# A change to a kernel

A Trainium2 kernel in Tile for eight cores. Each change is traced through the code before it is run; then its result is given, and at the end why.

## The inputs

From the reference program:

~~~python
kernel_name = 'mk_decoder_postln_d1_seqx_r8_f6d164'
~~~

The reference program's inputs, by name, type and shape, before any split over the cores:

~~~text
x: bfloat16 [64, 64, 128]
ctx_1024: bfloat16 [64, 64, 128]
L0_attn_Wqkv: bfloat16 [128, 384]
L0_attn_Wout: bfloat16 [128, 128]
L0_xattn_Wq: bfloat16 [128, 1024]
L0_xattn_bq: bfloat16 [1024]
L0_xattn_Wk: bfloat16 [128, 1024]
L0_xattn_bk: bfloat16 [1024]
L0_xattn_Wv: bfloat16 [128, 1024]
L0_xattn_bv: bfloat16 [1024]
L0_xattn_Wu: bfloat16 [1024, 128]
L0_xattn_bu: bfloat16 [128]
L0_ffn_Wg: bfloat16 [128, 8]
L0_ffn_Ws1: bfloat16 [128, 256]
L0_ffn_Ws3: bfloat16 [128, 256]
L0_ffn_Ws2: bfloat16 [256, 128]
L0_ffn_We1: bfloat16 [8, 128, 256]
L0_ffn_We3: bfloat16 [8, 128, 256]
L0_ffn_We2: bfloat16 [8, 256, 128]
~~~

## The kernel

This version passes the check below.

~~~python
import math
import numpy as np
import ml_dtypes
from concourse import mybir
ACT = mybir.ActivationFunctionType
ALU = mybir.AluOpType
F32 = mybir.dt.float32
BF16 = mybir.dt.bfloat16
F16 = mybir.dt.float16
U32 = mybir.dt.uint32
_MESH = ("core_a", "core_b", "hbm")
_R8 = math.sqrt(8.0)
def input_shard_spec():
    return {"x": (_MESH, None, None), "ctx_1024": (_MESH, None, None)}
def _tables():
    bf = ml_dtypes.bfloat16
    slopes = np.array([2.0 ** (-0.5 * (h + 1)) for h in range(16)], dtype=np.float32)
    k = np.arange(64)[:, None]
    q = np.arange(64)[None, :]
    ab = np.zeros((2, 64, 8, 64), dtype=np.float32)
    for h in range(16):
        ab[h % 2, :, h // 2, :] = np.where(k <= q, _R8 * slopes[h] * (k - q), -65504.0)
    ab = ab.reshape(128, 512).astype(np.float16)
    head = np.arange(128) // 8
    t = np.zeros((128, 142), dtype=np.float32)
    t[:, 0:128] = np.eye(128)
    for p in range(128):
        t[p, 128 + head[p] % 4] = 1.0
        t[p, 132 + (head[p] // 4) % 2] = 1.0
    t[:, 134:142] = np.arange(8)
    return t.astype(bf), ab
def kernel(tc, ins, outs):
    nc = tc.nc
    out = outs[0][:, :, :]
    ins = {k: v[(slice(None),) * len(v.shape)] for k, v in ins.items()}
    x, ctx = ins["x"], ins["ctx_1024"]
    t_id, t_ab = _tables()
    d_id = nc.inline_tensor(t_id, name="tab_id")
    d_ab = nc.inline_tensor(t_ab, name="tab_ab")
    with (
        tc.sbuf_pool(name="const", bufs=1) as cp,
        tc.sbuf_pool(name="act", bufs=1) as ap_,
        tc.sbuf_pool(name="wk", bufs=4) as wk,
        tc.sbuf_pool(name="coll", bufs=1) as xp,
        tc.psum_pool(name="ps", bufs=8) as ps,
    ):
        def bank(shape, name, dt=F32):
            return ps.tile(shape, dt, name=name, tag="s")
        xt = cp.tile([128, 4, 128], BF16, name="xt")
        ct = cp.tile([128, 4, 128], BF16, name="ct")
        cid = cp.tile([128, 142], BF16, name="cid")
        abias = cp.tile([128, 2, 2, 2, 64], F16, name="abias")
        wqkv = cp.tile([128, 384], BF16, name="wqkv")
        wout = cp.tile([128, 128], BF16, name="wout")
        xwq = cp.tile([128, 1024], BF16, name="xwq")
        xwk = cp.tile([128, 1024], BF16, name="xwk")
        xwv = cp.tile([128, 1024], BF16, name="xwv")
        wu = cp.tile([128, 4, 2, 128], BF16, name="wu")
        brow = cp.tile([9, 128], BF16, name="brow")
        bvrow = cp.tile([16, 64], BF16, name="bvrow")
        wg = cp.tile([128, 8], BF16, name="wg")
        w1 = cp.tile([128, 9, 256], BF16, name="w1")
        w3 = cp.tile([128, 9, 256], BF16, name="w3")
        w2 = cp.tile([128, 9, 2, 128], BF16, name="w2")
        ld = nc.sync
        ld.dma_start(out=xt[:], in_=x.flatten_outer_dims().rearrange("(n p) d -> p n d", p=128))
        nc.scalar.dma_start(out=cid[:], in_=d_id[:, :])
        ld.dma_start(out=wqkv[:], in_=ins["L0_attn_Wqkv"][:, :])
        nc.scalar.dma_start(out=abias[:].rearrange("p a b c q -> p (a b c q)"), in_=d_ab[:, :])
        ld.dma_start(out=ct[:], in_=ctx.flatten_outer_dims().rearrange("(n p) d -> p n d", p=128))
        ld.dma_start(out=xwk[:], in_=ins["L0_xattn_Wk"][:, :])
        ld.dma_start(out=xwv[:], in_=ins["L0_xattn_Wv"][:, :])
        ld.dma_start(out=wout[:], in_=ins["L0_attn_Wout"][:, :])
        ld.dma_start(out=brow[0:8, :], in_=ins["L0_xattn_bq"].rearrange("(r p) -> r p", p=128))
        ld.dma_start(out=brow[8:9, :], in_=ins["L0_xattn_bu"].unsqueeze(0))
        ld.dma_start(out=xwq[:], in_=ins["L0_xattn_Wq"][:, :])
        ld.dma_start(out=wg[:], in_=ins["L0_ffn_Wg"][:, :])
        ld.dma_start(out=bvrow[:], in_=ins["L0_xattn_bv"].rearrange("(r p) -> r p", p=64))
        wu5 = ins["L0_xattn_Wu"].rearrange("(j pp h2 dv) m -> pp dv j h2 m", j=4, pp=2, h2=2)
        for pp in range(2):
            for h2 in range(2):
                ld.dma_start(out=wu[pp * 64 : pp * 64 + 64, :, h2, :], in_=wu5[pp, :, :, h2, :])
        ld.dma_start(out=w1[:, 0, :], in_=ins["L0_ffn_Ws1"][:, :])
        ld.dma_start(out=w3[:, 0, :], in_=ins["L0_ffn_Ws3"][:, :])
        ld.dma_start(out=w2[:, 0], in_=ins["L0_ffn_Ws2"].rearrange("(c f) d -> f c d", f=128))
        ld.dma_start(out=w1[:, 1:9, :], in_=ins["L0_ffn_We1"].rearrange("e d f -> d e f"))
        ld.dma_start(out=w3[:, 1:9, :], in_=ins["L0_ffn_We3"].rearrange("e d f -> d e f"))
        ld.dma_start(out=w2[:, 1:9], in_=ins["L0_ffn_We2"].rearrange("e (c f) d -> f e c d", f=128))
        ident = cid[:, 0:128]
        vblk = cp.tile([128, 8, 8, 18], F16, name="vblk")
        nc.vector.memset(vblk[:], 0.0)
        mhalf = cp.tile([128, 1], F32, name="mhalf")
        nc.gpsimd.memset(mhalf[:], -0.5)
        ones1 = cp.tile([1, 128], F16, name="ones1")
        nc.gpsimd.memset(ones1[:], 1.0)
        onesq = cp.tile([128, 128], BF16, name="onesq")
        nc.gpsimd.memset(onesq[:], 1.0)
        nc.gpsimd.memset(vblk[0:64, :, :, 8:9], 1.0)
        nc.gpsimd.memset(vblk[64:128, :, :, 17:18], 1.0)
        xv = cp.tile([128, 4, 16, 65], F16, name="xv")
        nc.gpsimd.memset(xv[:, :, :, 64:65], 1.0)
        cst = cp.tile([128, 14], F32, name="cst")
        nc.vector.tensor_copy(cst[:], cid[:, 128:142])
        idx = cp.tile([128, 136], F16, name="idx")
        nc.gpsimd.tensor_copy(idx[:, 0:128], ident)
        idh = idx[:, 0:128]
        def transpose4(src, name, dt, idn, cpy):
            dst = ap_.tile([128, 512], dt, name=name)
            pt = bank([128, 512], "pt", dt)
            for n in range(4):
                nc.tensor.transpose(pt[:, n * 128 : n * 128 + 128], src[:, n, :], idn)
            cpy(dst[:], pt[:])
            return dst
        xT = transpose4(xt, "xT", BF16, ident, nc.vector.tensor_copy)
        pk = bank([128, 512], "pk")
        nc.tensor.matmul(pk[:], lhsT=wqkv[:, 128:256], rhs=xT[:], start=True, stop=True)
        pq = bank([128, 512], "pq")
        nc.tensor.matmul(pq[:], lhsT=wqkv[:, 0:128], rhs=xT[:], start=True, stop=True)
        ks = ap_.tile([128, 8, 64], F16, name="ks")
        nc.vector.tensor_copy(ks[:].rearrange("p b k -> p (b k)"), pk[:])
        kexp = ap_.tile([128, 8, 4, 64], F16, name="kexp")
        qexp = ap_.tile([128, 2, 512], F16, name="qexp")
        for j in range(2):
            nc.scalar.activation(qexp[:, j, :], pq[:], ACT.Copy, scale=cst[:, 4 + j : 5 + j])
        for j in range(4):
            nc.vector.tensor_scalar(kexp[:, :, j, :], ks[:], cst[:, j : j + 1], None, ALU.mult)
        xdup = ap_.tile([128, 8, 2, 64], BF16, name="xdup")
        for u in range(2):
            nc.gpsimd.tensor_copy(xdup[:, :, u, :], xT[:].rearrange("p (b k) -> p b k", b=8))
        cT = transpose4(ct, "cT", BF16, ident, nc.vector.tensor_copy)
        for hb in range(2):
            pv = bank([128, 4, 128], "pv")
            for b in range(4):
                nc.tensor.matmul(
                    pv[:, b, :],
                    lhsT=xdup[:, 4 * hb + b].rearrange("p u k -> p (u k)"),
                    rhs=wqkv[:, 256:384],
                    start=True,
                    stop=True,
                )
            for h2 in range(2):
                sl = slice(h2 * 64, h2 * 64 + 64)
                cpy = nc.vector.tensor_copy if h2 else nc.scalar.copy
                cpy(
                    vblk[sl, 4 * hb : 4 * hb + 4, :, h2 * 9 : h2 * 9 + 8],
                    pv[sl].rearrange("p b (r u d) -> p b r u d", r=8, u=2)[:, :, :, h2, :],
                )
        def ln_stats(r):
            st = wk.tile([128, 6], F32, name="st")
            nc.vector.bn_stats(st[:], r)
            mv = wk.tile([128, 2], F32, name="mv")
            nc.vector.bn_aggr(mv[:], st[:])
            ve = wk.tile([128, 1], F32, name="ve")
            nc.gpsimd.tensor_scalar(ve[:], mv[:, 1:2], 1e-5, None, ALU.add)
            rs = wk.tile([128, 1], F32, name="rs")
            nc.gpsimd.tensor_tensor(rs[:], ve[:], mhalf[:], ALU.pow)
            return mv, rs
        def ln_apply(dst, r, mv, rs):
            nc.vector.tensor_scalar(dst, r, mv[:, 0:1], rs[:], ALU.subtract, ALU.mult)
        x1T = ap_.tile([128, 512], F16, name="x1T")
        def self_attn(n):
            pT = wk.tile([128, 2, 2, 4, 64], F16, name="pT")
            for G in range(2):
                rows = slice(64 * G, 64 * G + 64)
                sc = bank([128, 2, 4, 64], "sc")
                for u in range(2):
                    b = 2 * n + u
                    for j in range(2):
                        for hh in range(2):
                            nc.tensor.matmul(
                                sc[:, u, 2 * j + hh, :],
                                lhsT=kexp[rows, b, 2 * hh : 2 * hh + 2, :].rearrange("p a k -> p (a k)"),
                                rhs=qexp[rows, j, b * 64 : b * 64 + 64],
                                start=u == 0 and j == 0 and hh == 0,
                                stop=False,
                                skip_group_check=True,
                            )
                nc.tensor.matmul(
                    sc[:].rearrange("p u r q -> p u (r q)"),
                    lhsT=idh,
                    rhs=abias[:, G].rearrange("p j h q -> p (j h q)").unsqueeze(1).to_broadcast([128, 2, 256]),
                    start=False,
                    stop=True,
                    skip_group_check=True,
                )
                nc.scalar.activation(pT[:, G], sc[:], ACT.Exp, scale=1.0 / _R8)
            po = bank([128, 16, 9], "po")
            for u in range(2):
                for p in range(8):
                    nc.tensor.matmul(
                        po[u * 64 : u * 64 + 64, 2 * p : 2 * p + 2, :].rearrange("q h d -> q (h d)"),
                        lhsT=pT[:, p // 4, u, p % 4, :],
                        rhs=vblk[:, 2 * n + u, p, :],
                        start=True,
                        stop=True,
                    )
            rc = wk.tile([128, 16, 1], F32, name="rc")
            nc.vector.reciprocal(rc[:], po[:, :, 8:9])
            on = wk.tile([128, 16, 8], F16, name="on")
            nc.vector.tensor_tensor(on[:], po[:, :, 0:8], rc[:].to_broadcast([128, 16, 8]), ALU.mult)
            poT = bank([128, 128], "poT", F16)
            nc.tensor.transpose(poT[:], on[:].rearrange("p h d -> p (h d)"), idh)
            oT = wk.tile([128, 128], F16, name="oT")
            nc.vector.tensor_copy(oT[:], poT[:])
            pr = bank([128, 128], "pr")
            nc.tensor.matmul(pr[:], lhsT=xT[:, n * 128 : n * 128 + 128], rhs=ident, start=True, stop=False)
            nc.tensor.matmul(pr[:], lhsT=oT[:], rhs=wout[:], start=False, stop=True)
            mv, rs = ln_stats(pr[:])
            x1 = wk.tile([128, 128], F16, name="x1")
            ln_apply(x1[:], pr[:], mv, rs)
            pt = bank([128, 128], "pt1", F16)
            nc.tensor.transpose(pt[:], x1[:], idh)
            nc.vector.tensor_copy(x1T[:, n * 128 : n * 128 + 128], pt[:])
        kT = ap_.tile([128, 8, 512], F16, name="kT")
        def kproj(p):
            pk2 = bank([128, 512], "pk2")
            nc.tensor.matmul(pk2[:], lhsT=xwk[:, p * 128 : p * 128 + 128], rhs=cT[:], start=True, stop=True)
            (nc.vector.tensor_copy if p % 4 == 3 else nc.scalar.copy)(kT[:, p, :], pk2[:])
        def vproj(n):
            for c in range(2):
                pv2 = bank([128, 512], "pv2")
                nc.tensor.matmul(
                    pv2[:], lhsT=cT[:, n * 128 : n * 128 + 128], rhs=xwv[:, c * 512 : c * 512 + 512], start=True, stop=True
                )
                (nc.vector.tensor_copy if c else nc.scalar.copy)(
                    xv[:, n, 8 * c : 8 * c + 8, 0:64], pv2[:].rearrange("p (h d) -> p h d", h=8)
                )
        bcol = cp.tile([128, 9], F32, name="bcol")
        wux = cp.tile([128, 8, 136], F16, name="wux")
        crow = cp.tile([1, 136], F16, name="crow")
        sgb = cp.tile([128, 8], F32, name="sgb")
        def consts():
            pb = bank([128, 9], "pb", BF16)
            nc.tensor.transpose(pb[:], brow[:], ident[0:9, 0:9])
            nc.vector.tensor_copy(bcol[:], pb[:])
        def consts2():
            buT = cp.tile([128, 1], F16, name="buT")
            nc.vector.tensor_copy(buT[:], bcol[:, 8:9])
            nc.gpsimd.tensor_copy(idx[:, 128:136], wg[:])
            psg = bank([128, 8], "psg")
            nc.tensor.matmul(psg[:], lhsT=onesq[:], rhs=wg[:], start=True, stop=True)
            nc.vector.tensor_copy(sgb[:], psg[:])
            bvT = cp.tile([128, 8], F16, name="bvT")
            for pp in range(2):
                pb2 = bank([128, 16], "pb2", BF16)
                nc.tensor.transpose(pb2[pp * 64 : pp * 64 + 64, :], bvrow[:], ident[0:16, 0:16])
                sl = slice(pp * 64, pp * 64 + 64)
                nc.vector.tensor_copy(
                    bvT[sl, :].rearrange("p (j h) -> p j h", j=4),
                    pb2[sl].rearrange("p (j a h) -> p j a h", j=4, a=2)[:, :, pp, :],
                )
            wuT = ap_.tile([128, 8, 128], BF16, name="wuT")
            wu8 = wu[:].rearrange("p j h m -> p (j h) m")
            for c in range(2):
                pw = bank([128, 4, 128], "pwT", BF16)
                for i in range(4):
                    nc.tensor.transpose(pw[:, i, :], wu8[:, 4 * c + i, :], ident)
                nc.vector.tensor_copy(wuT[:, 4 * c : 4 * c + 4, :], pw[:])
            nc.gpsimd.tensor_copy(wux[:, :, 0:128], wu8)
            pwg = bank([128, 8, 8], "pwg")
            for i in range(8):
                nc.tensor.matmul(pwg[:, i, :], lhsT=wuT[:, i, :], rhs=wg[:], start=True, stop=True)
            nc.vector.tensor_copy(wux[:, :, 128:136], pwg[:])
            pc = bank([1, 136], "pc")
            for i in range(8):
                nc.tensor.matmul(pc[:], lhsT=bvT[:, i : i + 1], rhs=wux[:, i, :], start=i == 0, stop=False)
            nc.tensor.matmul(pc[:], lhsT=buT[:], rhs=idx[:], start=False, stop=True)
            nc.vector.tensor_copy(crow[:], pc[:])
        qT = ap_.tile([128, 8, 512], F16, name="qT")
        def qproj(hf):
            ht = slice(hf * 256, hf * 256 + 256)
            for pp in range(4):
                pq2 = bank([128, 2, 256], "pq2")
                for k in range(2):
                    p = 2 * pp + k
                    nc.tensor.matmul(
                        pq2[:, k, :], lhsT=xwq[:, p * 128 : p * 128 + 128], rhs=x1T[:, ht], start=True, stop=True
                    )
                if pp == 3:
                    nc.vector.tensor_tensor(
                        qT[:, 2 * pp : 2 * pp + 2, ht],
                        pq2[:],
                        bcol[:, 2 * pp : 2 * pp + 2].unsqueeze(2).to_broadcast([128, 2, 256]),
                        ALU.add,
                    )
                else:
                    for k in range(2):
                        p = 2 * pp + k
                        nc.scalar.activation(qT[:, p, ht], pq2[:, k, :], ACT.Identity, bias=bcol[:, p : p + 1])
        x2 = ap_.tile([128, 4, 128], F16, name="x2")
        x2T = ap_.tile([128, 512], F16, name="x2T")
        ges = [wk.tile([128, 2, 8], F32, name=f"ge{h}") for h in range(2)]
        gate_exps = []
        def x_attn(n):
            pT = wk.tile([128, 2, 8, 64], F16, name="pT2")
            scs = [bank([128, 8, 64], "sc2") for _ in range(2)]
            for p in range(8):
                for u in range(2):
                    for h2 in range(2):
                        hs = slice(h2 * 64, h2 * 64 + 64)
                        ts = slice((2 * n + u) * 64, (2 * n + u) * 64 + 64)
                        nc.tensor.matmul(
                            scs[h2][u * 64 : u * 64 + 64, p, :], lhsT=kT[hs, p, ts], rhs=qT[hs, p, ts], start=True, stop=True
                        )
            for h2 in range(2):
                nc.scalar.activation(pT[:, h2], scs[h2][:], ACT.Exp, scale=0.125)
            oT = wk.tile([128, 4, 2, 2, 64], F16, name="oT2")
            for u in range(2):
                us = slice(u * 64, u * 64 + 64)
                on = wk.tile([128, 8, 64], F16, name="on2")
                for c in range(2):
                    po = bank([128, 4, 65], "po2")
                    for pi in range(4):
                        p = 4 * c + pi
                        for h2 in range(2):
                            nc.tensor.matmul(
                                po[h2 * 64 : h2 * 64 + 64, pi, :],
                                lhsT=pT[us, h2, p, :],
                                rhs=xv[us, n, 2 * p + h2, :],
                                start=True,
                                stop=True,
                            )
                    rc = wk.tile([128, 4, 1], F32, name="rc2")
                    nc.vector.reciprocal(rc[:], po[:, :, 64:65])
                    nc.vector.tensor_tensor(
                        on[:, 4 * c : 4 * c + 4, :], po[:, :, 0:64], rc[:].to_broadcast([128, 4, 64]), ALU.mult
                    )
                pt = bank([128, 512], "pt2", F16)
                for j in range(4):
                    nc.tensor.transpose(
                        pt[:, j * 128 : j * 128 + 128], on[:, 2 * j : 2 * j + 2, :].rearrange("p a d -> p (a d)"), idh
                    )
                nc.scalar.copy(oT[:, :, :, u, :], pt[:].rearrange("p (j h q) -> p j h q", j=4, h=2))
            pr = bank([128, 136], "pr2")
            nc.tensor.matmul(pr[:], lhsT=x1T[:, n * 128 : n * 128 + 128], rhs=idx[:], start=True, stop=False)
            nc.tensor.matmul(pr[:], lhsT=ones1[:], rhs=crow[:], start=False, stop=False)
            for i in range(8):
                nc.tensor.matmul(
                    pr[:],
                    lhsT=oT[:, i // 2, i % 2].rearrange("p u q -> p (u q)"),
                    rhs=wux[:, i, :],
                    start=False,
                    stop=i == 7,
                )
            mv, rs = ln_stats(pr[:, 0:128])
            t8 = wk.tile([128, 8], F32, name="t8")
            nc.vector.scalar_tensor_tensor(t8[:], sgb[:], mv[:, 0:1], pr[:, 128:136], ALU.mult, ALU.subtract)
            ge = ges[n // 2]
            gate_exps.append(nc.scalar.activation(ge[:, n % 2, :], t8[:], ACT.Exp, scale=rs[:]))
            ln_apply(x2[:, n, :], pr[:, 0:128], mv, rs)
            pt = bank([128, 128], "pt3", F16)
            nc.tensor.transpose(pt[:], x2[:, n, :], idh)
            nc.vector.tensor_copy(x2T[:, n * 128 : n * 128 + 128], pt[:])
        iota = cst[:, 6:14]
        wts = []
        def gates(hf):
            ge = ges[hf]
            g1 = wk.tile([128, 2, 8], F32, name="g1")
            nc.vector.tensor_scalar(g1[:], ge[:], 1.0, None, ALU.add)
            gt = wk.tile([128, 2, 8], F32, name="gt")
            nc.vector.reciprocal(gt[:], g1[:])
            m8 = wk.tile([128, 2, 8], F32, name="m8")
            i8 = wk.tile([128, 2, 8], U32, name="i8")
            for t in range(2):
                nc.vector.max(m8[:, t, :], gt[:, t, :])
                nc.vector.max_index(i8[:, t, :], m8[:, t, :], gt[:, t, :])
            sm = wk.tile([128, 2, 1], F32, name="sm")
            nc.vector.tensor_tensor(sm[:], m8[:, :, 0:1], m8[:, :, 1:2], ALU.add)
            rm = wk.tile([128, 2, 1], F32, name="rm")
            nc.vector.reciprocal(rm[:], sm[:])
            vn = wk.tile([128, 2, 2], F32, name="vn")
            nc.vector.scalar_tensor_tensor(
                vn[:], m8[:, :, 0:2], 1.0 / 3.0, rm[:].to_broadcast([128, 2, 2]), ALU.mult, ALU.mult
            )
            eq = wk.tile([128, 2, 2, 8], F32, name="eq")
            nc.vector.tensor_tensor(
                eq[:],
                iota.unsqueeze(1).unsqueeze(1).to_broadcast([128, 2, 2, 8]),
                i8[:, :, 0:2].unsqueeze(3).to_broadcast([128, 2, 2, 8]),
                ALU.is_equal,
            )
            nc.vector.tensor_tensor(eq[:], eq[:], vn[:].unsqueeze(3).to_broadcast([128, 2, 2, 8]), ALU.mult)
            wt = wk.tile([128, 2, 8], F16, name="wt")
            nc.vector.tensor_tensor(wt[:], eq[:, :, 0, :], eq[:, :, 1, :], ALU.add)
            wts.append(wt)
        xs = ap_.tile([128, 2, 8, 256], F16, name="xs")
        def weigh(hf):
            ht = slice(hf * 256, hf * 256 + 256)
            for e2 in range(4):
                pw = bank([128, 2, 256], "pw")
                for k in range(2):
                    for t in range(2):
                        nc.tensor.matmul(
                            pw[:, k, t * 128 : t * 128 + 128],
                            lhsT=wts[hf][:, t, 2 * e2 + k : 2 * e2 + k + 1].to_broadcast([128, 128]),
                            rhs=idh,
                            start=True,
                            stop=True,
                        )
                wb = wk.tile([128, 2, 256], F16, name="wb")
                nc.scalar.copy(wb[:], pw[:])
                nc.vector.tensor_tensor(
                    xs[:, hf, 2 * e2 : 2 * e2 + 2, :], wb[:], x2T[:, ht].unsqueeze(1).to_broadcast([128, 2, 256]), ALU.mult
                )
        mine = xp.tile([128, 2, 256], BF16, name="mine")
        every = xp.tile([128, 2, 8, 256], BF16, name="every")
        def ffn(hf):
            ht = slice(hf * 256, hf * 256 + 256)
            py = bank([128, 2, 128], "py")
            for t in range(2):
                nc.tensor.matmul(
                    py[:, t, :],
                    lhsT=x2T[:, hf * 256 + t * 128 : hf * 256 + t * 128 + 128],
                    rhs=idh,
                    start=t == 0,
                    stop=False,
                    skip_group_check=True,
                )
            for e in range(9):
                pa = bank([128, 512], "pa")
                for c in range(2):
                    nc.tensor.matmul(
                        pa[:, c * 256 : c * 256 + 256],
                        lhsT=w1[:, e, c * 128 : c * 128 + 128],
                        rhs=x2T[:, ht],
                        start=True,
                        stop=True,
                    )
                pb = bank([128, 512], "pbb")
                rb = x2T[:, ht] if e == 0 else xs[:, hf, e - 1, :]
                for c in range(2):
                    nc.tensor.matmul(
                        pb[:, c * 256 : c * 256 + 256], lhsT=w3[:, e, c * 128 : c * 128 + 128], rhs=rb, start=True, stop=True
                    )
                sl = wk.tile([128, 512], BF16, name="sl")
                ins_ = nc.scalar.activation(sl[:], pa[:], ACT.Silu)
                silus.append(ins_)
                hh = wk.tile([128, 2, 256], BF16, name="hh")
                hv = hh[:].rearrange("p c t -> p (c t)")
                if e == 0:
                    nc.vector.scalar_tensor_tensor(hv, pb[:], 1.0 / 3.0, sl[:], ALU.mult, ALU.mult)
                else:
                    nc.vector.tensor_tensor(hv, pb[:], sl[:], ALU.mult)
                for c in range(2):
                    for t in range(2):
                        nc.tensor.matmul(
                            py[:, t, :],
                            lhsT=hh[:, c, t * 128 : t * 128 + 128],
                            rhs=w2[:, e, c, :],
                            start=False,
                            stop=e == 8 and c == 1,
                            skip_group_check=True,
                        )
            for t in range(2):
                mv, rs = ln_stats(py[:, t, :])
                ln_apply(mine[:, hf, t * 128 : t * 128 + 128], py[:, t, :], mv, rs)
        silus = []
        for p in range(2):
            kproj(p)
        self_attn(0)
        consts()
        self_attn(1)
        for p in range(2, 8):
            kproj(p)
        vproj(0)
        vproj(1)
        self_attn(2)
        self_attn(3)
        qproj(0)
        consts2()
        x_attn(0)
        x_attn(1)
        vproj(2)
        vproj(3)
        qproj(1)
        x_attn(2)
        x_attn(3)
        gates(0)
        gates(1)
        weigh(0)
        weigh(1)
        of = out.flatten_outer_dims().rearrange("(r f n p) d -> f p r n d", p=128, f=2, n=2)
        with tc.collective(replica_groups=[list(range(8))], shared_outs=[every[:]], sems=2) as cc:
            for hf in range(2):
                ffn(hf)
                inc = cc.remote_dma_broadcast_einops(
                    every[:, hf], mine[:, hf], remote_sem=cc.sems[hf], repeat="R p f -> S p R f"
                )
                cc.wait_inc(cc.sems[hf], inc, acquire=[every[:, hf]])
                for n, eng in enumerate((nc.sync, nc.scalar)):
                    eng.dma_start(out=of[hf, :, :, n, :], in_=every[:, hf, :, n * 128 : n * 128 + 128])
        for g in gate_exps:
            pass
~~~

## The check

Each version is built for the chip and then run in the instruction-level simulator with its race detector on. The run must end, and the outputs must be finite and agree with the reference within bounds. A version can fail by a data race, a semaphore race, a deadlock, NaN or inf, wrong values, a read of memory that it has not written, or a refusal by the build. The simulator fills memory that was never written with NaN and refuses most reads of bytes that still belong to an earlier tile. Tile gives a tile its slot at its first write; tiles of one tag take their slots in the order in which the code first writes them, while other ready work may be reordered; a deadlock over slots is found when the kernel is built.

## Change 1, to the kernel above

~~~diff
--- before.py
+++ after.py
@@ -158,7 +158,10 @@
         def ln_apply(dst, r, mv, rs):
             nc.vector.tensor_scalar(dst, r, mv[:, 0:1], rs[:], ALU.subtract, ALU.mult)
         x1T = ap_.tile([128, 512], F16, name="x1T")
+        done = set()
         def self_attn(n):
+            for _ in range(n):
+                yield
             pT = wk.tile([128, 2, 2, 4, 64], F16, name="pT")
             for G in range(2):
                 rows = slice(64 * G, 64 * G + 64)
@@ -184,6 +187,7 @@
                     skip_group_check=True,
                 )
                 nc.scalar.activation(pT[:, G], sc[:], ACT.Exp, scale=1.0 / _R8)
+            yield
             po = bank([128, 16, 9], "po")
             for u in range(2):
                 for p in range(8):
@@ -198,19 +202,24 @@
             nc.vector.reciprocal(rc[:], po[:, :, 8:9])
             on = wk.tile([128, 16, 8], F16, name="on")
             nc.vector.tensor_tensor(on[:], po[:, :, 0:8], rc[:].to_broadcast([128, 16, 8]), ALU.mult)
+            yield
             poT = bank([128, 128], "poT", F16)
             nc.tensor.transpose(poT[:], on[:].rearrange("p h d -> p (h d)"), idh)
             oT = wk.tile([128, 128], F16, name="oT")
             nc.vector.tensor_copy(oT[:], poT[:])
+            yield
             pr = bank([128, 128], "pr")
             nc.tensor.matmul(pr[:], lhsT=xT[:, n * 128 : n * 128 + 128], rhs=ident, start=True, stop=False)
             nc.tensor.matmul(pr[:], lhsT=oT[:], rhs=wout[:], start=False, stop=True)
             mv, rs = ln_stats(pr[:])
+            yield
             x1 = wk.tile([128, 128], F16, name="x1")
             ln_apply(x1[:], pr[:], mv, rs)
+            yield
             pt = bank([128, 128], "pt1", F16)
             nc.tensor.transpose(pt[:], x1[:], idh)
             nc.vector.tensor_copy(x1T[:, n * 128 : n * 128 + 128], pt[:])
+            done.add(("self", n))
         kT = ap_.tile([128, 8, 512], F16, name="kT")
         def kproj(p):
             pk2 = bank([128, 512], "pk2")
@@ -233,7 +242,10 @@
             pb = bank([128, 9], "pb", BF16)
             nc.tensor.transpose(pb[:], brow[:], ident[0:9, 0:9])
             nc.vector.tensor_copy(bcol[:], pb[:])
+            done.add("bcol")
         def consts2():
+            while "bcol" not in done:
+                yield
             buT = cp.tile([128, 1], F16, name="buT")
             nc.vector.tensor_copy(buT[:], bcol[:, 8:9])
             nc.gpsimd.tensor_copy(idx[:, 128:136], wg[:])
@@ -256,18 +268,24 @@
                 for i in range(4):
                     nc.tensor.transpose(pw[:, i, :], wu8[:, 4 * c + i, :], ident)
                 nc.vector.tensor_copy(wuT[:, 4 * c : 4 * c + 4, :], pw[:])
-            nc.gpsimd.tensor_copy(wux[:, :, 0:128], wu8)
+            nc.vector.tensor_copy(wux[:, :, 0:128], wu8)
+            yield
+            yield
             pwg = bank([128, 8, 8], "pwg")
             for i in range(8):
                 nc.tensor.matmul(pwg[:, i, :], lhsT=wuT[:, i, :], rhs=wg[:], start=True, stop=True)
             nc.vector.tensor_copy(wux[:, :, 128:136], pwg[:])
+            yield
             pc = bank([1, 136], "pc")
             for i in range(8):
                 nc.tensor.matmul(pc[:], lhsT=bvT[:, i : i + 1], rhs=wux[:, i, :], start=i == 0, stop=False)
             nc.tensor.matmul(pc[:], lhsT=buT[:], rhs=idx[:], start=False, stop=True)
             nc.vector.tensor_copy(crow[:], pc[:])
+            done.add("consts")
         qT = ap_.tile([128, 8, 512], F16, name="qT")
         def qproj(hf):
+            while not {("self", 2 * hf), ("self", 2 * hf + 1)} <= done:
+                yield
             ht = slice(hf * 256, hf * 256 + 256)
             for pp in range(4):
                 pq2 = bank([128, 2, 256], "pq2")
@@ -287,11 +305,18 @@
                     for k in range(2):
                         p = 2 * pp + k
                         nc.scalar.activation(qT[:, p, ht], pq2[:, k, :], ACT.Identity, bias=bcol[:, p : p + 1])
+                if pp % 2:
+                    yield
+            done.add(("q", hf))
         x2 = ap_.tile([128, 4, 128], F16, name="x2")
         x2T = ap_.tile([128, 512], F16, name="x2T")
         ges = [wk.tile([128, 2, 8], F32, name=f"ge{h}") for h in range(2)]
-        gate_exps = []
         def x_attn(n):
+            while not {("q", n // 2), "kv"} <= done:
+                yield
+            if n % 2:
+                yield
+                yield
             pT = wk.tile([128, 2, 8, 64], F16, name="pT2")
             scs = [bank([128, 8, 64], "sc2") for _ in range(2)]
             for p in range(8):
@@ -305,7 +330,9 @@
             for h2 in range(2):
                 nc.scalar.activation(pT[:, h2], scs[h2][:], ACT.Exp, scale=0.125)
             oT = wk.tile([128, 4, 2, 2, 64], F16, name="oT2")
+            ons = []
             for u in range(2):
+                yield
                 us = slice(u * 64, u * 64 + 64)
                 on = wk.tile([128, 8, 64], F16, name="on2")
                 for c in range(2):
@@ -325,12 +352,19 @@
                     nc.vector.tensor_tensor(
                         on[:, 4 * c : 4 * c + 4, :], po[:, :, 0:64], rc[:].to_broadcast([128, 4, 64]), ALU.mult
                     )
+                ons.append(on)
+            for u in range(2):
+                yield
+                on = ons[u]
                 pt = bank([128, 512], "pt2", F16)
                 for j in range(4):
                     nc.tensor.transpose(
                         pt[:, j * 128 : j * 128 + 128], on[:, 2 * j : 2 * j + 2, :].rearrange("p a d -> p (a d)"), idh
                     )
                 nc.scalar.copy(oT[:, :, :, u, :], pt[:].rearrange("p (j h q) -> p j h q", j=4, h=2))
+            yield
+            while "consts" not in done:
+                yield
             pr = bank([128, 136], "pr2")
             nc.tensor.matmul(pr[:], lhsT=x1T[:, n * 128 : n * 128 + 128], rhs=idx[:], start=True, stop=False)
             nc.tensor.matmul(pr[:], lhsT=ones1[:], rhs=crow[:], start=False, stop=False)
@@ -343,17 +377,22 @@
                     stop=i == 7,
                 )
             mv, rs = ln_stats(pr[:, 0:128])
+            yield
             t8 = wk.tile([128, 8], F32, name="t8")
             nc.vector.scalar_tensor_tensor(t8[:], sgb[:], mv[:, 0:1], pr[:, 128:136], ALU.mult, ALU.subtract)
             ge = ges[n // 2]
-            gate_exps.append(nc.scalar.activation(ge[:, n % 2, :], t8[:], ACT.Exp, scale=rs[:]))
+            nc.scalar.activation(ge[:, n % 2, :], t8[:], ACT.Exp, scale=rs[:])
+            done.add(("ge", n))
             ln_apply(x2[:, n, :], pr[:, 0:128], mv, rs)
+            yield
             pt = bank([128, 128], "pt3", F16)
             nc.tensor.transpose(pt[:], x2[:, n, :], idh)
             nc.vector.tensor_copy(x2T[:, n * 128 : n * 128 + 128], pt[:])
+            done.add(("x2", n))
         iota = cst[:, 6:14]
-        wts = []
         def gates(hf):
+            while not {("x2", 2 * hf), ("x2", 2 * hf + 1)} <= done:
+                yield
             ge = ges[hf]
             g1 = wk.tile([128, 2, 8], F32, name="g1")
             nc.vector.tensor_scalar(g1[:], ge[:], 1.0, None, ALU.add)
@@ -382,9 +421,10 @@
             nc.vector.tensor_tensor(eq[:], eq[:], vn[:].unsqueeze(3).to_broadcast([128, 2, 2, 8]), ALU.mult)
             wt = wk.tile([128, 2, 8], F16, name="wt")
             nc.vector.tensor_tensor(wt[:], eq[:, :, 0, :], eq[:, :, 1, :], ALU.add)
-            wts.append(wt)
+            yield
+            yield from weigh(hf, wt)
         xs = ap_.tile([128, 2, 8, 256], F16, name="xs")
-        def weigh(hf):
+        def weigh(hf, wt):
             ht = slice(hf * 256, hf * 256 + 256)
             for e2 in range(4):
                 pw = bank([128, 2, 256], "pw")
@@ -392,7 +432,7 @@
                     for t in range(2):
                         nc.tensor.matmul(
                             pw[:, k, t * 128 : t * 128 + 128],
-                            lhsT=wts[hf][:, t, 2 * e2 + k : 2 * e2 + k + 1].to_broadcast([128, 128]),
+                            lhsT=wt[:, t, 2 * e2 + k : 2 * e2 + k + 1].to_broadcast([128, 128]),
                             rhs=idh,
                             start=True,
                             stop=True,
@@ -402,6 +442,8 @@
                 nc.vector.tensor_tensor(
                     xs[:, hf, 2 * e2 : 2 * e2 + 2, :], wb[:], x2T[:, ht].unsqueeze(1).to_broadcast([128, 2, 256]), ALU.mult
                 )
+                yield
+            done.add(("xs", hf))
         mine = xp.tile([128, 2, 256], BF16, name="mine")
         every = xp.tile([128, 2, 8, 256], BF16, name="every")
         def ffn(hf):
@@ -416,7 +458,7 @@
                     stop=False,
                     skip_group_check=True,
                 )
-            for e in range(9):
+            def up(e):
                 pa = bank([128, 512], "pa")
                 for c in range(2):
                     nc.tensor.matmul(
@@ -426,21 +468,24 @@
                         start=True,
                         stop=True,
                     )
+                sl = wk.tile([128, 512], BF16, name="sl")
+                nc.scalar.activation(sl[:], pa[:], ACT.Silu)
+                return sl
+            def gate(e, sl):
                 pb = bank([128, 512], "pbb")
                 rb = x2T[:, ht] if e == 0 else xs[:, hf, e - 1, :]
                 for c in range(2):
                     nc.tensor.matmul(
                         pb[:, c * 256 : c * 256 + 256], lhsT=w3[:, e, c * 128 : c * 128 + 128], rhs=rb, start=True, stop=True
                     )
-                sl = wk.tile([128, 512], BF16, name="sl")
-                ins_ = nc.scalar.activation(sl[:], pa[:], ACT.Silu)
-                silus.append(ins_)
                 hh = wk.tile([128, 2, 256], BF16, name="hh")
                 hv = hh[:].rearrange("p c t -> p (c t)")
                 if e == 0:
                     nc.vector.scalar_tensor_tensor(hv, pb[:], 1.0 / 3.0, sl[:], ALU.mult, ALU.mult)
                 else:
                     nc.vector.tensor_tensor(hv, pb[:], sl[:], ALU.mult)
+                return hh
+            def down(e, hh):
                 for c in range(2):
                     for t in range(2):
                         nc.tensor.matmul(
@@ -451,43 +496,61 @@
                             stop=e == 8 and c == 1,
                             skip_group_check=True,
                         )
+            sls, hhs = {}, {}
+            for i in range(9 + 3):
+                if i < 9:
+                    sls[i] = up(i)
+                if 0 <= i - 1 < 9:
+                    if i == 2:
+                        while ("xs", hf) not in done:
+                            yield
+                    hhs[i - 1] = gate(i - 1, sls.pop(i - 1))
+                if 0 <= i - 3:
+                    down(i - 3, hhs.pop(i - 3))
+                yield
             for t in range(2):
                 mv, rs = ln_stats(py[:, t, :])
                 ln_apply(mine[:, hf, t * 128 : t * 128 + 128], py[:, t, :], mv, rs)
-        silus = []
-        for p in range(2):
-            kproj(p)
-        self_attn(0)
-        consts()
-        self_attn(1)
-        for p in range(2, 8):
-            kproj(p)
-        vproj(0)
-        vproj(1)
-        self_attn(2)
-        self_attn(3)
-        qproj(0)
-        consts2()
-        x_attn(0)
-        x_attn(1)
-        vproj(2)
-        vproj(3)
-        qproj(1)
-        x_attn(2)
-        x_attn(3)
-        gates(0)
-        gates(1)
-        weigh(0)
-        weigh(1)
+        def kv():
+            for p in range(8):
+                kproj(p)
+                if p == 3:
+                    consts()
+                if p % 2:
+                    yield
+            for n in range(4):
+                vproj(n)
+                yield
+            done.add("kv")
+        def run(threads):
+            while threads:
+                alive = []
+                for t in threads:
+                    try:
+                        next(t)
+                        alive.append(t)
+                    except StopIteration:
+                        pass
+                threads = alive
+        run(
+            [self_attn(n) for n in range(4)]
+            + [kv()]
+            + [qproj(0), qproj(1)]
+            + [x_attn(0), x_attn(1)]
+            + [consts2()]
+            + [x_attn(2), x_attn(3)]
+            + [gates(0)]
+        )
         of = out.flatten_outer_dims().rearrange("(r f n p) d -> f p r n d", p=128, f=2, n=2)
         with tc.collective(replica_groups=[list(range(8))], shared_outs=[every[:]], sems=2) as cc:
-            for hf in range(2):
-                ffn(hf)
+            def send(hf):
                 inc = cc.remote_dma_broadcast_einops(
                     every[:, hf], mine[:, hf], remote_sem=cc.sems[hf], repeat="R p f -> S p R f"
                 )
                 cc.wait_inc(cc.sems[hf], inc, acquire=[every[:, hf]])
                 for n, eng in enumerate((nc.sync, nc.scalar)):
                     eng.dma_start(out=of[hf, :, :, n, :], in_=every[:, hf, :, n * 128 : n * 128 + 128])
-        for g in gate_exps:
-            pass
+            run([gates(1), ffn(0)])
+            send(0)
+            run([ffn(1)])
+            send(1)
~~~

### Trace

1. The diff in order.
 - `done` is a new Python set, and `self_attn` becomes a generator with `n` leading yields and five inner ones. `wk` tags `pT`, `on`, `oT`, `mv`, `rs`, `x1` and bank `pr` may now live across yields.
 - `consts` marks `bcol`.
 - `consts2` becomes a generator, and the `wux[:, :, 0:128]` copy moves from gpsimd to vector.
 - `qproj` waits on two `self` marks.
 - `x_attn` waits on `q` and `kv`. Both `on2` tiles are made before either transpose, and it waits on `consts` before `pr2`.
 - `gates` waits on `x2`, then runs `weigh(hf, wt)`. The `wts` and `gate_exps` lists go.
 - `ffn` is split into `up`, `gate` and `down` with lags 1 and 3.
 - `kv`, `run` and `send` are new, and `gates(1)` now runs inside the collective with `ffn(0)`.

2. Does every thread end? Number the rounds of the first `run`. `self_attn(n)` does scores in round n+1, `po` n+2, `poT` n+3, `pr` n+4, `x1` n+5, `pt1` n+6. The `self` marks therefore come in rounds 6, 7, 8 and 9.
 `kv` does p=0,1 in round 1, p=2,3 with `consts()` in round 2, p=6,7 in round 4, `vproj(0..3)` in rounds 5 to 8, and marks `kv` in round 9.
 `qproj(0)` starts in round 7 (it is listed after the self threads) and marks in round 9. `qproj(1)` starts in round 9 and marks in round 11.
 `consts2` passes `bcol` in round 2, writes `pwg` in round 4 and `pc` in round 5, and marks `consts`.
 `x_attn(0)` does scores in round 9, `x_attn(1)` in 11, `x_attn(2)` in 11, `x_attn(3)` in 13. Their `x2` marks come in rounds 16, 18, 18 and 20. `gates(0)` runs in round 18, and `weigh` ends in round 23. No Python loop spins for ever.

3. Does the emitted order put each write ahead of its reads?
 - `bcol` is written in round 2 and read from round 7. `x1T[:, 0:256]` is complete in round 7, before `qproj(0)` in that round.
 - `x1T[:, 256:512]` completes in round 9 by `self_attn(3)`, first in the list, before `qproj(1)`.
 - `kT` is complete in round 4 and `xv` in round 8. `x_attn` begins in round 9.
 - `crow` and `wux` are complete in round 5, and `pr2` first reads them in round 14. `idx[:, 128:136]` is written in round 2.
 - `ges[0]` gets its halves in rounds 15 and 17, before `gates(0)` in 18.
 Tile tracks those accesses and places the semaphores, so an emitted write-before-read is enough; no read of unwritten bytes arises here.

4. `on2` has four slots, and two tiles per call now stay live. Can allocation form a cycle? The write order is:
 - round 10: x0u0 (#1)
 - round 11: x0u1 (#2)
 - round 12: the transpose of #1 comes first, then x1u0 (#3) and x2u0 (#4)
 - round 13: the transpose of #2, then x1u1 (#5) and x2u1 (#6)
 - round 14: transposes of #3 and #4, then x3u0 (#7)
 - round 15: transposes of #5 and #6; between them in the list nothing new from x1 or x2; then x3u1 (#8).
 #5 needs one of four slots after #1 was last read in round 12. #6 needs #2, read earlier in round 13. #7 needs #3, read in 14. #8 needs #4, read in 14. Live tiles peak at four after #6, exactly the pool, and each reuse follows its last read in code.

5. Other `wk` tags. `pT2` and `oT2` are made four times in all, within four slots. `pT` likewise. `mv` and `rs` cross one yield: `self_attn(n)` writes in round n+4 and reads in n+5, so two are live. For x, `pr2` rounds are 14, 16, 16 and 18, and readers finish one round later, so again at most two. `on`, `oT` and `x1` span one yield, with consecutive threads one round apart and the older first. `wt` has two instances. None reaches five.

6. PSUM tag `s` has eight banks. Most tiles are written and drained inside one segment. The exceptions are `pr` (at most two live), `pr2` (two) and `py`. `scs` holds two more, both drained by the Exp in the same segment. In `ffn(0)`, `py` stays while `pa`, `pbb` and the `pw` of `weigh(1)` come and go: four at most in code order. Every release precedes the reuse that could need it, so no slot cycle.

7. `ffn` by hand. i=0: `up(0)`. i=1: `up(1)`, `gate(0)`. i=2: the mark `("xs", 0)` is already set, then `up(2)` has run and `gate(1)` follows. i=3: `up(3)`, `gate(2)`, `down(0)`. i=6: `gate(5)`, `down(3)`. i=9: `gate(8)`, `down(6)`. i=11: `down(8)` with `stop` at c=1. `sl` has two live and `hh` three (i-3, i-2, i-1), both under four. All nine experts run once, in order, into `py`.
 The first `py` matmul has start at t=0 and clears the bank's bits. The t=1 matmul then finds them clear and overwrites, which the Trainium skill's PSUM page describes for a shared bank. The interleaved matmuls go to other banks, and so leave those bits alone.

8. Does `gates(1)` in the collective come ahead of `ffn(1)`? `("x2", 2)` and `("x2", 3)` were marked in rounds 18 and 20, so it runs at once. `weigh(1)` writes `xs[:, 1]` and marks in round 6, while `ffn(0)` reads only `xs[:, 0]`. `run` returns after both end, and `ffn(1)` meets its mark set. `wt` passes as an argument, so half 1 uses its own weights.

9. `send(0)` then `run([ffn(1)])` then `send(1)` keeps the earlier order of broadcast, wait and stores, with `cc.sems[0]` and `cc.sems[1]` each used once. `ffn(1)` writes `mine[:, 1]` while the broadcast reads `mine[:, 0]`: disjoint bytes. No semaphore is shared.

10. Operand check: the moved `wux` copy is vector, SBUF bf16 to SBUF F16, [128, 8, 128] on both sides, legal. Its consumer `pc` follows in round 5, with the `pwg` copy also on vector writing columns 128:136.
 PE row tiles: `scs[h2]` keeps each row half in its own bank, and each `po2` tile takes a single `us` half, so interleaving does not place two row tiles in one live bank.

11. Forecast: no fault was met. The riskiest new access is the sixth `on2` tile, with all four slots live; `pt` transposing `ons[u]` of `x_attn(0)` earlier in rounds 12 and 13 frees slots in time. The arithmetic is unchanged, so the outputs should agree with the reference.

Verdict before the run: it passes the check (chance of passing: 91 in 100).

### Result

The version passed the check.

## Why change 1 passed

A near version read memory that it had not written, or went out of bounds:

~~~text
concourse.bass_interp.WorkerFailure: Worker process crashed during simulation: 1 (exit code 1), 2 (exit code 1), 3 (exit code 1), 4 (exit code 1), 5 (exit code 1), 6 (exit code 1), 7 (exit code 1), 8 (exit code 1)
Worker 1 raised RuntimeError: Attempt to read data for sbuf tensor bcol_211 (id: 37) accessed memory that's uninitialized
(The other workers' errors are in this exception's `raised`, and on stderr.)
~~~

From that version to this one:

~~~diff
--- before.py
+++ after.py
@@ -243,5 +243,8 @@
             nc.tensor.transpose(pb[:], brow[:], ident[0:9, 0:9])
             nc.vector.tensor_copy(bcol[:], pb[:])
+            done.add("bcol")
         def consts2():
+            while "bcol" not in done:
+                yield
             buT = cp.tile([128, 1], F16, name="buT")
             nc.vector.tensor_copy(buT[:], bcol[:, 8:9])
~~~

The version holds because every buffer is written, in emitted order, before its first read. The easiest place to break that was `bcol`.

`run` steps its threads in list order. Up to its first bare yield, `kv()` emits `kproj(0)` and `kproj(1)`. `consts()`, which writes `bcol`, comes at `p == 3`, in round 2. `consts2()` is also stepped in round 1. Its first instruction after the guard, `nc.vector.tensor_copy(buT[:], bcol[:, 8:9])`, would be emitted one round before the write. Tile orders a read behind writes already emitted, so it would have had none to wait for.

The near version lacks `done.add("bcol")` and `while "bcol" not in done: yield`, and in its run all eight workers crash; the one error printed, worker 1's, says that `bcol_211` "accessed memory that's uninitialized". With these three added lines, `consts2` yields in round 1. In round 2 `kv()` precedes it in the list, so write and mark come first, and the copy follows. The message names the buffer, not the reading instruction; that it is the `buT` copy follows from the code, since `qproj` reads `bcol` from round 7 only.

The old kernel called `consts()` long before `consts2()`, in plain order. The rule comes from the code's order and the message.

On a chip. No chip run of this version is shown, and a pass in the simulator leaves that open.

The trace in hindsight. The forecast was right. Step 2 decided it: "`consts2` passes `bcol` in round 2" is the guard at work, though the trace never asked what stands without it. Step 3 is false: "`bcol` is written in round 2 and read from round 7". The first read is `tensor_copy(buT[:], bcol[:, 8:9])` in round 2, behind `kv()` in the same round; round 7 is the first `qproj` read. So this margin, list order within one round, went unchecked, and step 11 named the sixth `on2` tile as riskiest instead. Two smaller slips change nothing. In step 3 `wux` is complete in round 4, not 5, and its first reader is the `pc` matmul in round 5. In step 5 only one `mv` and `rs` pair of `self_attn` is live in code order, not two, since the older thread reads its pair in round n+5 before the next one writes. The other round counts recount correctly, and the other slot counts hold as upper bounds. The pass settles the slot doubts of steps 4 to 6.

To carry over. When straight calls become generators stepped round by round, list for each shared tile the round and list position of its writer and of every reader, including the first lines of threads that start in round 1.
